# Graph block: neighbour sums, batch-norm MLP, edge-softmax attention, feed-forward network

A Trainium2 kernel in raw Bass, and a series of changes to it. Each change is traced through the code, then its result is given.

The kernel runs its parts one after another, each with its own semaphores; `clear()` zeroes and frees those in `part_sems` in front of an all-engine barrier. Inside a part every engine has its own program; `walk` peels the first two trips of `U = 4` steps, runs a `Fori` loop and peels the tail, and `back` gives the batch of a lagging stage. In `edges0` Pool gathers source rows, PE multiplies them by a same-destination mask, ACT copies the sums out of PSUM, Pool scatters them to `agg`, and SP sends the first and last row of each of a batch's `T` tiles of 128 edges aside. `edges1` does the same for attention with a running maximum, exponentials and denominators, and `joins0` and `joins1` combine the runs that cross tiles. Counting semaphores order the work inside a part, and many buffers have four slots, one per batch modulo 4.

## The inputs

The reference program's inputs, by name, type and shape:

~~~text
x: float32 [100000, 128]
src: int32 [50000]
dst: int32 [50000]
edge_attr_64: float32 [50000, 64]
L0_gnn_W1: float32 [128, 128]
L0_gnn_b1: float32 [128]
L0_gnn_gamma: float32 [128]
L0_gnn_beta: float32 [128]
L0_gnn_W2: float32 [128, 128]
L0_gnn_b2: float32 [128]
L0_gnn_eps: float32 []
L1_gnn_Wq: float32 [128, 128]
L1_gnn_bq: float32 [128]
L1_gnn_Wk: float32 [128, 128]
L1_gnn_bk: float32 [128]
L1_gnn_Wv: float32 [128, 128]
L1_gnn_bv: float32 [128]
L1_gnn_We: float32 [64, 128]
L1_gnn_Wskip: float32 [128, 128]
L1_gnn_bskip: float32 [128]
L1_gnn_g1: float32 [128]
L1_gnn_b1: float32 [128]
L1_gnn_g2: float32 [128]
L1_gnn_b2: float32 [128]
L1_gnn_Wf1: float32 [128, 512]
L1_gnn_bf1: float32 [512]
L1_gnn_Wf2: float32 [512, 128]
L1_gnn_bf2: float32 [128]
~~~

## The kernel

This version passes the check below. Parts that the changes do not touch are left out, as marked.

~~~python
from contextlib import ExitStack
import concourse.bass as bass
from concourse import mybir
ALU = mybir.AluOpType
ACT = mybir.ActivationFunctionType
F32 = mybir.dt.float32
BF16 = mybir.dt.bfloat16
I32 = mybir.dt.int32
U32 = mybir.dt.uint32
P = 128
D = 128
T = 4
B = T * P
H = 8
C = D // H
DE = 64
FF = 4 * D
U = 4
LN_EPS = 1e-5
BN_EPS = 1e-5
LOW = -1e30
PAD = 200000
SKIP = 1 << 20
def walk(eng, steps, lag, body):
    full = (steps - 1) // U
    if full <= 2:
        for i in range(steps + lag):
            body(i // U, i % U)
        return
    for i in range(2 * U):
        body(i // U, i % U)
    with eng.Fori(2, full) as j:
        for u in range(U):
            body(j, u)
    for i in range(full * U, steps + lag):
        body(i // U, i % U)
def back(j, u, lag):
    k = u - lag
    return j + k // U, k % U, j * U + k
def ready_values(eng, *values):
    return [v if isinstance(v, int) else eng.to_reg(v) for v in values]
def works(i, steps):
    return not isinstance(i, int) or 0 <= i < steps
def late(j, n=1):
    return not isinstance(j, int) or j >= n
def build(nc, x, src, dst, edge_attr, W1, gamma, beta, W2, b2, eps, Wq, bq, Wk, bk, Wv, bv, We, Wskip, bskip,
          g1, b1, g2, b2n, Wf1, bf1, Wf2, bf2, out):
    N = x.shape[0]
    E = src.shape[0]
    NB = -(-E // B)
    NG = -(-N // B)
    E_LAST = E - (NB - 1) * B
    N_LAST = N - (NG - 1) * B
    P_LAST = next(p for p in (128, 112, 96, 80, 64, 48, 32, 16) if N_LAST % p == 0 and N_LAST // p <= T)
    T_LAST = N_LAST // P_LAST
    NI = NB * T * 2
    CI = next(c for c in range(1, NI + 1) if NI % c == 0 and NI // c <= P)
    PI = NI // CI
    ZC = next(c for c in range(4096, 0, -1) if N % c == 0)
    agg = nc.dram_tensor("agg", [N, D], F32).ap()
    x1 = nc.dram_tensor("x1", [N, D], F32).ap()
    rows_side = nc.dram_tensor("rows_side", [2, NI, D], F32).ap()
    soft_side = nc.dram_tensor("soft_side", [NI, 2 * H], F32).ap()
    breaks = nc.dram_tensor("breaks", [NB, T, H, P + 1], F32).ap()
    keys = nc.dram_tensor("keys", [1, NI], F32).ap()
    key_rows = nc.dram_tensor("key_rows", [1, NI], I32).ap()
# ... lines 67 to 70 left out
    def group(dram, g):
        p, t = geometry(g)
        rows = dram[bass.ds(g * B, p * t), :] if not isinstance(g, int) else dram[g * B:g * B + p * t, :]
        return rows.rearrange("(p t) d -> p t d", t=t)
    with ExitStack() as ctx:
        def keep(name, shape, dt=F32):
            return ctx.enter_context(nc.sbuf_tensor(name, shape, dt))
        part_sems = []
        def sem(name):
            part_sems.append(nc.alloc_semaphore(name))
            return part_sems[-1]
        def clear():
            nc.clear_and_free_semaphores(part_sems[:])
            nc.all_engine_barrier()
            part_sems.clear()
        ident = keep("ident", [P, P])
        idx_cols = keep("idx_cols", [P, NB, 3, T], I32)
        dst_cols = keep("dst_cols", [P, NB, T])
        same_item = keep("same_item", [P, NI])
        count_item = keep("count_item", [P, NI])
# ... lines 91 to 120 left out
        with ExitStack() as part:
            def sb(name, shape, dt=F32):
                return part.enter_context(nc.sbuf_tensor(name, shape, dt))
            def ps(name, shape):
                return part.enter_context(nc.psum_tensor(name, shape, F32))
# ... lines 126 to 154 left out
            with nc.Block() as block:
# ... lines 156 to 213 left out
                def _(pool):
                    pool.memset(ident[:], 0.0).then_inc(s_id0, 1)
                    pool.memset(head_of[:], 1.0).then_inc(s_ho, 1)
                    pool.wait_ge(s_id0, 1)
                    pool.affine_select(out=ident[:], in_=ident[:], compare_op=ALU.not_equal, fill=1.0, base=0,
                                       pattern=[[-1, P]], channel_multiplier=1).then_inc(s_id, 1)
                    pool.wait_ge(s_ho, 1)
                    pool.affine_select(out=head_of[:], in_=head_of[:], compare_op=ALU.is_ge, fill=0.0, base=0,
                                       pattern=[[1, D]], channel_multiplier=-C).then_inc(s_ho, 1)
                    pool.wait_ge(s_ho, 2)
                    pool.affine_select(out=head_of[:], in_=head_of[:], compare_op=ALU.is_ge, fill=0.0, base=C - 1,
                                       pattern=[[-1, D]], channel_multiplier=C).then_inc(s_ho, 1)
                @block.vector
                def _(dve):
# ... lines 228 to 235 left out
                    dve.memset(brk[:], LOW).then_inc(s_mem, 1)
                    dve.wait_ge(s_idx, (6 if tail else 3) * 16)
                    for to, frm in ((dst_f, dst_i), (next_f, next_i), (src_f, src_i)):
                        dve.tensor_copy(to[:].rearrange("b t e -> b (t e)"), frm[:]).then_inc(s_f, 1)
                    dve.wait_ge(s_f, 3)
                    dve.tensor_tensor(eq[:], dst_f[:], next_f[:], ALU.is_equal).then_inc(s_eq, 1)
                    dve.wait_ge(s_eq, 1)
                    dve.scalar_tensor_tensor(out=row_f[:], in0=eq[:], scalar=float(SKIP), in1=dst_f[:],
# ... lines 244 to 256 left out
                    dve.tensor_scalar(brk[:, :, 1:P], eq[:, :, 0:P - 1], -1.0, -LOW, ALU.add, ALU.mult)\
                       .then_inc(s_brk, 1)
                    dve.tensor_copy(ends[:], dst_f[:, :, 0:P:P - 1]).then_inc(s_ends, 1)
                    dve.wait_ge(s_keyb, 16)
                    dve.memset(same_item[:], 0.0).then_inc(s_item, 1)
# ... lines 262 to 302 left out
                def _(pe):
                    pe.wait_ge(s_id, 1)
                    pe.wait_ge(s_eq, 6)
                    for n, table in enumerate((dst_f, src_f, row_f)):
                        for t in range(T):
                            mm = pe.transpose(turn[:, n, t * P:t * P + NB], table[:, t, :], ident[0:NB, 0:NB])
                        mm.then_inc(s_turn, 1)
                    pe.wait_ge(s_w, 16 * 38)
                    pe.transpose(turn[:, 3, 0:D], W1_l[:], ident[:])
                    pe.transpose(turn[:, 3, D:2 * D], W2_l[:], ident[:]).then_inc(s_turn, 1)
# ... lines 313 to 325 left out
        nodes1(nc, sem, NG, group, geometry, x1, agg, out, half, mid, root_d, ident, Wskip_s, Wf1_s, Wf2_s, onesB,
               bskip_3, bf2_3,
               g1_col, b1_col, bf1_col, g1_row, g2_row, b2n_row)
def scatter_rows(pool, dram, index, rows, last_row):
    return pool.indirect_dma_start(dram, bass.IndirectOffsetOnAxis(index, 0), rows, None,
                                   bounds_check=last_row, oob_is_err=False)
def gather_rows(pool, rows, dram, index, last_row):
    return pool.indirect_dma_start(rows, None, dram, bass.IndirectOffsetOnAxis(index, 0), bounds_check=last_row)
def prepare_batch(dve, i, u, idx, dst_f, idx_cols, dst_cols, idx_ready, dstf_ready):
    dve.tensor_copy(idx[:, u], idx_cols[:, bass.ds(i, 1)].rearrange("p b k t -> p (b k) t")).then_inc(idx_ready, 1)
    dve.tensor_copy(dst_f[:, u], dst_cols[:, bass.ds(i, 1)].rearrange("p b t -> p (b t)")).then_inc(dstf_ready, 1)
def side_rows(side, i, end):
    view = side.rearrange("(b t e) d -> b t e d", t=T, e=2)
    return view[bass.ds(i, 1), :, end, :]
def edges0(nc, sem, NB, NI, x, agg, side, ident, idx_cols, dst_cols, N):
    with ExitStack() as part:
        def sb(name, shape, dt=F32):
            return part.enter_context(nc.sbuf_tensor(name, shape, dt))
        idx = sb("e0_idx", [P, U, 3, T], I32)
        dst_f = sb("e0_dst_f", [P, U, T])
        rows = sb("e0_rows", [P, U, T, D])
        same = sb("e0_same", [P, U, T, P])
        sums = sb("e0_sums", [P, U, T, D])
        spread = part.enter_context(nc.psum_tensor("e0_spread", [P, 2, T, P], F32))
        total = part.enter_context(nc.psum_tensor("e0_total", [P, 2, T, D], F32))
        idx_ready, dstf_ready = sem("e0_idx_ready"), sem("e0_dstf_ready")
        spread_ready, same_ready = sem("e0_spread_ready"), sem("e0_same_ready")
        total_ready, sums_ready = sem("e0_total_ready"), sem("e0_sums_ready")
        begun = sem("e0_begun")
        gathered = [sem(f"e0_gathered{u}") for u in range(U)]
        scattered = [sem(f"e0_scattered{u}") for u in range(U)]
        sided = [sem(f"e0_sided{u}") for u in range(U)]
        with nc.Block() as block:
            @block.vector
            def _(dve):
                dve.memset(dst_f[:], 0.0).then_inc(begun, 1)
                dve.wait_ge(begun, 1)
                def body(j, u):
                    i = j * U + u
                    if works(i, NB):
                        if late(j):
                            dve.wait_ge(scattered[u], j * T * 16)
                        prepare_batch(dve, i, u, idx, dst_f, idx_cols, dst_cols, idx_ready, dstf_ready)
                    jb, ub, ib = back(j, u, 1)
                    if works(ib, NB):
                        dve.wait_ge(spread_ready, ib + 1)
                        dve.wait_ge(dstf_ready, ib + 1)
                        if late(jb):
                            dve.wait_ge(total_ready, ib - U + 1)
                        dve.tensor_tensor(same[:, ub], spread[:, ub % 2],
                                          dst_f[:, ub].unsqueeze(2).to_broadcast([P, T, P]),
                                          ALU.is_equal).then_inc(same_ready, 1)
                walk(dve, NB, 1, body)
            @block.tensor
            def _(pe):
                def body(j, u):
                    i = j * U + u
                    if works(i, NB):
                        pe.wait_ge(dstf_ready, i + 1)
                        if not isinstance(i, int) or i >= 2:
                            pe.wait_ge(same_ready, i - 1)
                        for t in range(T):
                            mm = pe.transpose(spread[:, u % 2, t, :], dst_f[:, u, t:t + 1].to_broadcast([P, P]),
                                              ident[:])
                        mm.then_inc(spread_ready, 1)
                    jb, ub, ib = back(j, u, 2)
                    if works(ib, NB):
                        pe.wait_ge(same_ready, ib + 1)
                        pe.wait_ge(gathered[ub], (jb + 1) * T * 16)
                        if not isinstance(ib, int) or ib >= 2:
                            pe.wait_ge(sums_ready, ib - 1)
                        for t in range(T):
                            mm = pe.matmul(total[:, ub % 2, t, :], same[:, ub, t, :], rows[:, ub, t, :],
                                           start=True, stop=True)
                        mm.then_inc(total_ready, 1)
                walk(pe, NB, 2, body)
            @block.scalar
            def _(act):
                def body(j, u):
                    i = j * U + u
                    act.wait_ge(total_ready, i + 1)
                    if late(j):
                        act.wait_ge(scattered[u], j * T * 16)
                        act.wait_ge(sided[u], j * 32)
                    act.activation(sums[:, u], total[:, u % 2], ACT.Copy).then_inc(sums_ready, 1)
                walk(act, NB, 0, body)
            @block.gpsimd
            def _(pool):
                last_row = pool.to_reg(N - 1)
                def body(j, u):
                    i = j * U + u
                    if works(i, NB):
                        now, free = ready_values(pool, i + 1, i - U + 1)
                        pool.wait_ge(begun, 1)
                        pool.wait_ge(idx_ready, now)
                        if late(j):
                            pool.wait_ge(total_ready, free)
                        for t in range(T):
                            gather_rows(pool, rows[:, u, t, :], x, idx[:, u, 0, t:t + 1].bitcast(U32), last_row)\
                                .then_inc(gathered[u], 16)
                    jb, ub, ib = back(j, u, 3)
                    if works(ib, NB):
                        (now,) = ready_values(pool, ib + 1)
                        pool.wait_ge(begun, 1)
                        pool.wait_ge(sums_ready, now)
                        for t in range(T):
                            scatter_rows(pool, agg, idx[:, ub, 2, t:t + 1].bitcast(U32), sums[:, ub, t, :], last_row)\
                                .then_inc(scattered[ub], 16)
                walk(pool, NB, 3, body)
                for u in range(U):
                    pool.wait_ge(scattered[u], len(range(u, NB, U)) * T * 16)
            @block.sync
            def _(sp):
                def body(j, u):
                    i = j * U + u
                    sp.wait_ge(sums_ready, i + 1)
                    for end, p in enumerate((0, P - 1)):
                        sp.dma_start(side_rows(side, i, end), sums[p:p + 1, u]).then_inc(sided[u], 16)
                walk(sp, NB, 0, body)
                for u in range(U):
                    sp.wait_ge(sided[u], len(range(u, NB, U)) * 32)
def joins0(nc, sem, NI, CI, PI, side, agg, ident, same_item, count_item, row_item, N):
    with ExitStack() as part:
        items = part.enter_context(nc.sbuf_tensor("j0_items", [PI, CI, D], F32))
        flat = part.enter_context(nc.sbuf_tensor("j0_flat", [D, NI], F32))
        run = part.enter_context(nc.sbuf_tensor("j0_run", [D, NI], F32))
        turn = part.enter_context(nc.psum_tensor("j0_turn", [P, CI, P], F32))
# ... lines 453 to 456 left out
            def _(sp):
                sp.dma_start(items[:], side.rearrange("(c p) d -> p c d", p=PI)).then_inc(s_in, 16)
            @block.tensor
            def _(pe):
                pe.wait_ge(s_in, 16)
                for c in range(CI):
                    mm = pe.transpose(turn[:, c, 0:PI], items[:, c, :], ident[0:PI, 0:PI])
                mm.then_inc(s_turn, 1)
                pe.wait_ge(s_flat, 2)
                for c in range(CI):
                    mm = pe.transpose(turn[0:PI, c, :], run[:, c * PI:(c + 1) * PI], ident[:])
                mm.then_inc(s_back, 1)
            @block.vector
            def _(dve):
                dve.wait_ge(s_turn, 1)
                dve.tensor_tensor(flat[:].rearrange("d (c p) -> d c p", p=PI), turn[:, :, 0:PI],
                                  count_item[:].rearrange("d (c p) -> d c p", p=PI), ALU.mult).then_inc(s_flat, 1)
                dve.wait_ge(s_flat, 1)
                dve.tensor_tensor_scan(run[:], same_item[:], flat[:], 0.0, ALU.mult, ALU.add).then_inc(s_flat, 1)
                dve.wait_ge(s_back, 1)
                dve.tensor_copy(items[:], turn[0:PI]).then_inc(s_rows, 1)
            @block.gpsimd
            def _(pool):
                pool.wait_ge(s_rows, 1)
                for c in range(CI):
                    scatter_rows(pool, agg, row_item[:, c:c + 1].bitcast(U32), items[:, c, :], N - 1)\
                        .then_inc(s_out, 16)
                pool.wait_ge(s_out, CI * 16)
def stats(nc, sem, NG, N, group, geometry, x, agg, eps1, half, W1T, gamma_col, beta_col, bn_scale, bn_shift,
          ident):
    with ExitStack() as part:
        def sb(name, shape, dt=F32):
            return part.enter_context(nc.sbuf_tensor(name, shape, dt))
# ... lines 490 to 499 left out
        G = part.enter_context(nc.psum_tensor("st_G", [D, 512], F32))
        M = part.enter_context(nc.psum_tensor("st_M", [D, 4, 512], F32))
        M_row = part.enter_context(nc.psum_tensor("st_row", [1, 512], F32))
# ... lines 503 to 506 left out
        with nc.Block() as block:
            @block.sync
            def _(sp):
                def body(j, u):
                    g = j * U + u
                    p, t = geometry(g)
                    if late(j):
                        sp.wait_ge(h_ready, g - U + 1)
                    sp.dma_start(xs[0:p, u, 0:t], group(x, g)).then_inc(x_in[u], 16)
                    sp.dma_start(ags[0:p, u, 0:t], group(agg, g)).then_inc(agg_in[u], 16)
                walk(sp, NG, 0, body)
            @block.vector
# ... lines 519 to 522 left out
                def body(j, u):
                    g = j * U + u
                    p, t = geometry(g)
                    dve.wait_ge(x_in[u], (j + 1) * 16)
                    dve.wait_ge(agg_in[u], (j + 1) * 16)
                    if late(j):
                        dve.wait_ge(h_used, g - U + 1)
                    dve.scalar_tensor_tensor(out=h[0:p, u, 0:t, 0:D], in0=xs[0:p, u, 0:t], scalar=eps1[0:p],
                                             in1=ags[0:p, u, 0:t], op0=ALU.mult, op1=ALU.add).then_inc(h_ready, 1)
# ... lines 532 to 549 left out
            def _(pool):
                pool.wait_ge(fin_d, 5)
                pool.tensor_tensor(small[:, 1:2], small[:, 0:1], half[:, 0:1], ALU.pow).then_inc(fin_g, 1)
            @block.tensor
            def _(pe):
                def body(j, u):
                    g = j * U + u
                    p, t = geometry(g)
                    pe.wait_ge(h_ready, g + 1)
                    for c in range(t):
                        first = isinstance(g, int) and g == 0 and c == 0
                        last = isinstance(g, int) and g == NG - 1 and c == t - 1
                        mm = pe.matmul(G[:, 0:D + 1], h[0:p, u, c, 0:D], h[0:p, u, c, :], start=first, stop=last)
                    mm.then_inc(h_used, 1)
                walk(pe, NG, 0, body)
                pe.wait_ge(fin_d, 1)
                pe.transpose(M_row[0:1, 0:D], gram[:, D:D + 1], ident[:]).then_inc(fin_p, 1)
                pe.wait_ge(fin_d, 2)
                pe.matmul(M[:, 0, 0:D], mean_row[:], mean_row[:], start=True, stop=True).then_inc(fin_p, 1)
                pe.wait_ge(fin_d, 3)
                pe.matmul(M[:, 1, 0:D], cov[:], W1T[:], start=True, stop=True).then_inc(fin_p, 1)
                pe.matmul(M[:, 3, 0:1], W1T[:], gram[:, D:D + 1], start=True, stop=True).then_inc(fin_p, 1)
                pe.wait_ge(fin_d, 4)
                pe.matmul(M[:, 2, 0:1], prod[:], ones[:], start=True, stop=True).then_inc(fin_p, 1)
class Norm:
    def __init__(self, part, nc, sem, name):
        def sb(what, last):
            return part.enter_context(nc.sbuf_tensor(f"{name}_{what}", [P, U, T] + last, F32))
# ... lines 578 to 613 left out
def nodes0(nc, sem, NG, group, geometry, x, agg, x1, eps1, half, mid, root_d, ident, W1T, W2T, bn_scale, bn_shift,
           onesB, b2_3):
    with ExitStack() as part:
        def sb(name, shape, dt=F32):
            return part.enter_context(nc.sbuf_tensor(name, shape, dt))
        def ps(name):
            return part.enter_context(nc.psum_tensor(name, [P, 2, T * P], F32))
# ... lines 621 to 635 left out
        with nc.Block() as block:
            @block.sync
            def _(sp):
                def body(j, u):
                    g = j * U + u
                    if works(g, NG):
                        p, t = geometry(g)
                        if late(j):
                            sp.wait_ge(y_ready, g - U + 1)
                        sp.dma_start(xs[0:p, u, 0:t], group(x, g)).then_inc(x_in[u], 16)
                        sp.dma_start(ags[0:p, u, 0:t], group(agg, g)).then_inc(agg_in[u], 16)
                    jb, ub, gb = back(j, u, 4)
                    if works(gb, NG):
                        p, t = geometry(gb)
                        sp.wait_ge(o_ready, gb + 1)
                        sp.dma_start(group(x1, gb), o[0:p, ub, 0:t]).then_inc(x1_out[ub], 16)
                walk(sp, NG, 4, body)
                for u in range(U):
                    sp.wait_ge(x1_out[u], len(range(u, NG, U)) * 16)
            @block.vector
            def _(dve):
                def body(j, u):
                    g = j * U + u
                    if works(g, NG):
                        p, t = geometry(g)
                        dve.wait_ge(x_in[u], (j + 1) * 16)
                        dve.wait_ge(agg_in[u], (j + 1) * 16)
                        if late(j):
                            dve.wait_ge(turned_ready, g - U + 1)
                        dve.scalar_tensor_tensor(out=h[0:p, u, 0:t], in0=xs[0:p, u, 0:t], scalar=eps1[0:p],
                                                 in1=ags[0:p, u, 0:t], op0=ALU.mult, op1=ALU.add)\
                           .then_inc(h_ready, 1)
                    jb, ub, gb = back(j, u, 3)
                    if works(gb, NG):
                        p, t = geometry(gb)
                        dve.wait_ge(lin2_ready, gb + 1)
                        if late(jb):
                            dve.wait_ge(o_ready, gb - U + 1)
                        dve.tensor_tensor(y[0:p, ub, 0:t], lin2[0:p, gb_parity(ub), 0:t * D].rearrange(
                            "p (t d) -> p t d", d=D), xs[0:p, ub, 0:t], ALU.add).then_inc(y_ready, 1)
                        norm_stats(dve, n1, y[:, ub], p, t, ub, gb, y_ready)
                    jb, ub, gb = back(j, u, 4)
                    if works(gb, NG):
                        p, t = geometry(gb)
                        if late(jb):
                            dve.wait_ge(x1_out[ub], jb * 16)
                        norm_apply(dve, n1, o[:, ub], y[:, ub], p, t, ub, gb, o_ready)
                walk(dve, NG, 4, body)
            @block.gpsimd
            def _(pool):
                def body(j, u):
                    g = j * U + u
                    p, t = geometry(g)
                    norm_root(pool, n1, p, t, u, g, half, mid, root_d)
                walk(pool, NG, 0, body)
            @block.scalar
            def _(act):
                def body(j, u):
                    g = j * U + u
                    if works(g, NG):
                        p, t = geometry(g)
                        act.wait_ge(turned_ready, g + 1)
                        if late(j):
                            act.wait_ge(lin1_ready, g - U + 1)
                        act.activation(hT[:, u, 0:t * p], turned[:, u % 2, 0:t * p], ACT.Copy)\
                           .then_inc(hT_ready, 1)
                    jb, ub, gb = back(j, u, 1)
                    if works(gb, NG):
                        p, t = geometry(gb)
                        act.wait_ge(lin1_ready, gb + 1)
                        if late(jb):
                            act.wait_ge(lin2_ready, gb - U + 1)
                        act.activation(rT[:, ub, 0:t * p], lin1[:, gb_parity(ub), 0:t * p], ACT.Relu,
                                       bias=bn_shift[:], scale=bn_scale[:]).then_inc(rT_ready, 1)
                walk(act, NG, 1, body)
            @block.tensor
            def _(pe):
                def body(j, u):
                    g = j * U + u
                    if works(g, NG):
# ... lines 716 to 719 left out
                        for c in range(t):
                            mm = pe.transpose(turned[:, u % 2, c * p:(c + 1) * p], h[0:p, u, c, :], ident[0:p, 0:p])
                        mm.then_inc(turned_ready, 1)
                    jb, ub, gb = back(j, u, 1)
                    if works(gb, NG):
# ... lines 725 to 746 left out
def edges1(nc, sem, NB, E_LAST, N, x1, agg, edge_attr, side, soft_side, breaks, ident, idx_cols, dst_cols,
           Wq_s, Wk_s, Wv_s, We_s, onesB, bq_3):
    TH = T * H
    with ExitStack() as part:
        def sb(name, shape, dt=F32):
            return part.enter_context(nc.sbuf_tensor(name, shape, dt))
        def ps(name, shape):
            return part.enter_context(nc.psum_tensor(name, shape, F32))
# ... lines 755 to 779 left out
        logitT_p = misc[0:TH, 0:P]
        top_p = misc[:, P:P + TH]
        den_p = misc[:, 2 * P:2 * P + TH]
        idx_ready, dstf_ready = sem("e1_idx_ready"), sem("e1_dstf_ready")
        xs_in = [sem(f"e1_xs_in{u}") for u in range(U)]
        xd_in = [sem(f"e1_xd_in{u}") for u in range(U)]
        ea_in = [sem(f"e1_ea_in{u}") for u in range(U)]
        brk_in = [sem(f"e1_brk_in{u}") for u in range(U)]
        scattered = [sem(f"e1_scattered{u}") for u in range(U)]
        sided = [sem(f"e1_sided{u}") for u in range(U)]
        begun = sem("e1_begun")
        ea_set, turned_ready, xT_ready = sem("e1_ea_set"), sem("e1_turned_ready"), sem("e1_xT_ready")
        kqv_ready, q_ready, qk_ready, logit_ready = sem("e1_kqv_ready"), sem("e1_q_ready"), sem("e1_qk_ready"), sem("e1_logit_ready")
        logitT_ready, run_ready, top_ready = sem("e1_logitT_ready"), sem("e1_run_ready"), sem("e1_top_ready")
        topT_ready, diff_ready, ex_ready = sem("e1_topT_ready"), sem("e1_diff_ready"), sem("e1_ex_ready")
        top_kept, spread_ready, same_ready = sem("e1_top_kept"), sem("e1_spread_ready"), sem("e1_same_ready")
        exv_ready, sums_ready, rden_ready, att_ready = sem("e1_exv_ready"), sem("e1_sums_ready"), sem("e1_rden_ready"), sem("e1_att_ready")
        den_kept = sem("e1_den_kept")
        with nc.Block() as block:
            @block.gpsimd
            def _(pool):
                last_row = pool.to_reg(N - 1)
                def body(j, u):
                    i = j * U + u
                    if works(i, NB):
                        now, free = ready_values(pool, i + 1, i - U + 1)
                        pool.wait_ge(begun, 1)
                        pool.wait_ge(idx_ready, now)
                        if late(j):
                            pool.wait_ge(turned_ready, free)
                        for t in range(T):
                            gather_rows(pool, xs[:, u, t, :], x1, idx[:, u, 0, t:t + 1].bitcast(U32), last_row)\
                                .then_inc(xs_in[u], 16)
                            gather_dst(pool, xd[:, u, t, :], x1, idx[:, u, 1, t:t + 1].bitcast(U32), last_row)\
                                .then_inc(xd_in[u], 16)
                    jb, ub, ib = back(j, u, 3)
                    if works(ib, NB):
                        (now,) = ready_values(pool, ib + 1)
                        pool.wait_ge(begun, 1)
                        pool.wait_ge(att_ready, now)
                        for t in range(T):
                            scatter_rows(pool, agg, idx[:, ub, 2, t:t + 1].bitcast(U32), att[:, ub, t, :], last_row)\
                                .then_inc(scattered[ub], 16)
                walk(pool, NB, 3, body)
                for u in range(U):
                    pool.wait_ge(scattered[u], len(range(u, NB, U)) * T * 16)
            @block.sync
            def _(sp):
                sp.wait_ge(ea_set, 1)
                def body(j, u):
                    i = j * U + u
                    if works(i, NB):
                        if late(j):
                            sp.wait_ge(turned_ready, i - U + 1)
                        if isinstance(i, int) and i == NB - 1:
                            full, rest = E_LAST // P, E_LAST % P
# ... lines 836 to 846 left out
                        if late(j):
                            sp.wait_ge(top_ready, i - U + 1)
                        sp.dma_start(brk[:, u], breaks[bass.ds(i, 1)].rearrange("b t h e -> (b t h) e"))\
                          .then_inc(brk_in[u], 16)
                    jb, ub, ib = back(j, u, 3)
                    if works(ib, NB):
                        sp.wait_ge(att_ready, ib + 1)
                        sp.wait_ge(den_kept, ib + 1)
                        sp.wait_ge(top_kept, ib + 1)
                        for end, p in enumerate((0, P - 1)):
                            sp.dma_start(side_rows(side, ib, end), att[p:p + 1, ub]).then_inc(sided[ub], 16)
                            sp.dma_start(side_rows(soft_side, ib, end), soft[p:p + 1, ub]).then_inc(sided[ub], 16)
                walk(sp, NB, 3, body)
                for u in range(U):
                    sp.wait_ge(sided[u], len(range(u, NB, U)) * 64)
            @block.scalar
            def _(act):
                def body(j, u):
                    i = j * U + u
                    if works(i, NB):
                        act.wait_ge(turned_ready, i + 1)
                        if not isinstance(i, int) or i >= 1:
                            act.wait_ge(kqv_ready, i)
                        act.activation(xsT[:], xsT_p[:], ACT.Copy)
                        act.activation(xdT[:], xdT_p[:], ACT.Copy)
                        act.activation(eaT[:], eaT_p[:], ACT.Copy).then_inc(xT_ready, 1)
                    jb, ub, ib = back(j, u, 1)
                    if works(ib, NB):
                        act.wait_ge(diff_ready, ib + 1)
                        if not isinstance(ib, int) or ib >= 1:
                            act.wait_ge(sums_ready, ib)
                        act.activation(ex[:], diff[:], ACT.Exp, scale=float(C) ** -0.5).then_inc(ex_ready, 1)
                    if works(i, NB):
                        act.wait_ge(kqv_ready, i + 1)
                        if not isinstance(i, int) or i >= 1:
                            act.wait_ge(qk_ready, i)
                        act.activation(q[:], q_p[:], ACT.Copy).then_inc(q_ready, 1)
                walk(act, NB, 1, body)
            @block.vector
            def _(dve):
                dve.memset(ea[:], 1.0).then_inc(ea_set, 1)
                dve.memset(xd[:], 0.0).then_inc(begun, 1)
                def body(j, u):
                    i = j * U + u
                    if works(i, NB):
                        if late(j):
                            dve.wait_ge(scattered[u], j * T * 16)
                        prepare_batch(dve, i, u, idx, dst_f, idx_cols, dst_cols, idx_ready, dstf_ready)
                    jb, ub, ib = back(j, u, 2)
                    if works(ib, NB):
                        dve.wait_ge(sums_ready, ib + 1)
                        dve.reciprocal(rden[:], den_p).then_inc(rden_ready, 1)
                        if late(jb):
                            dve.wait_ge(sided[ub], jb * 64)
                            dve.wait_ge(scattered[ub], jb * T * 16)
                        dve.tensor_copy(soft[:, ub, :, H:2 * H], den_p.rearrange("p (t h) -> p t h", h=H))\
                           .then_inc(den_kept, 1)
                        dve.wait_ge(rden_ready, ib + 1)
                        dve.tensor_tensor(att[:, ub].rearrange("p t (h c) -> p (t h) c", c=C),
                                          wide[:].rearrange("p t (h c) -> p (t h) c", c=C),
                                          rden[:].unsqueeze(2).to_broadcast([P, TH, C]), ALU.mult)\
                           .then_inc(att_ready, 1)
                    jb, ub, ib = back(j, u, 1)
                    if works(ib, NB):
# ... lines 911 to 920 left out
                        dve.tensor_tensor_scan(top[:, ::-1], brk[:, ub, 1:P + 1][:, ::-1], run[:, ::-1], LOW,
                                               ALU.add, ALU.max).then_inc(top_ready, 1)
                        dve.wait_ge(spread_ready, ib + 1)
                        dve.wait_ge(dstf_ready, ib + 1)
                        dve.tensor_tensor(same[:], wide[:], dst_f[:, ub].unsqueeze(2).to_broadcast([P, T, P]),
                                          ALU.is_equal).then_inc(same_ready, 1)
                        dve.wait_ge(topT_ready, ib + 1)
                        dve.tensor_tensor(diff[:], logit[:], top_p, ALU.subtract).then_inc(diff_ready, 1)
                        if late(jb):
                            dve.wait_ge(sided[ub], jb * 64)
                        dve.tensor_copy(soft[:, ub, :, 0:H], top_p.rearrange("p (t h) -> p t h", h=H))\
                           .then_inc(top_kept, 1)
                        dve.wait_ge(ex_ready, ib + 1)
                        dve.tensor_tensor(exv[:].rearrange("p t (h c) -> p (t h) c", c=C),
                                          v_p[:].rearrange("p (n c) -> p n c", c=C),
                                          ex[:].unsqueeze(2).to_broadcast([P, TH, C]), ALU.mult)\
                           .then_inc(exv_ready, 1)
                walk(dve, NB, 2, body)
            @block.tensor
            def _(pe):
                def body(j, u):
                    i = j * U + u
                    if works(i, NB):
# ... lines 944 to 949 left out
                        for t in range(T):
                            pe.transpose(xsT_p[:, t], xs[:, u, t], ident[:])
                            pe.transpose(xdT_p[:, t], xd[:, u, t], ident[:])
                            mm = pe.transpose(eaT_p[:, t], ea[:, u, t], ident[:])
                        mm.then_inc(turned_ready, 1)
                    jb, ub, ib = back(j, u, 1)
                    if works(ib, NB):
                        pe.wait_ge(logit_ready, ib + 1)
                        pe.transpose(logitT_p, logit[:], ident[:]).then_inc(logitT_ready, 1)
                        pe.wait_ge(dstf_ready, ib + 1)
                        if not isinstance(ib, int) or ib >= 1:
                            pe.wait_ge(att_ready, ib)
                            pe.wait_ge(den_kept, ib)
                        pe.wait_ge(top_ready, ib + 1)
                        for t in range(T):
                            mm = pe.transpose(wide[:, t, :], dst_f[:, ub, t:t + 1].to_broadcast([P, P]), ident[:])
                        mm.then_inc(spread_ready, 1)
                        pe.transpose(top_p, top[:], ident[0:TH, 0:TH]).then_inc(topT_ready, 1)
                        pe.wait_ge(exv_ready, ib + 1)
                        for t in range(T):
                            pe.matmul(wide[:, t, :], same[:, t, :], exv[:, t, :], start=True, stop=True)
                            mm = pe.matmul(den_p[:, t * H:(t + 1) * H], same[:, t, :], ex[:, t * H:(t + 1) * H],
                                           start=True, stop=True)
                        mm.then_inc(sums_ready, 1)
                    if works(i, NB):
                        pe.wait_ge(xT_ready, i + 1)
                        if not isinstance(i, int) or i >= 1:
                            pe.wait_ge(q_ready, i)
                        add_bias(pe, q_p[:], onesB, bq_3, P, T)
# ... lines 979 to 986 left out
                walk(pe, NB, 1, body)
def gather_dst(pool, rows, dram, index, last_row):
    return pool.indirect_dma_start(rows, None, dram, bass.IndirectOffsetOnAxis(index, 0), bounds_check=last_row,
                                   oob_is_err=False)
def joins1(nc, sem, NI, CI, PI, side, soft_side, agg, ident, same_item, count_item, row_item, head_of, N):
    with ExitStack() as part:
        def sb(name, shape, dt=F32):
            return part.enter_context(nc.sbuf_tensor(name, shape, dt))
# ... lines 995 to 1006 left out
        turn = part.enter_context(nc.psum_tensor("j1_turn", [P, 2, 2, 512], F32))
# ... lines 1008 to 1012 left out
        with nc.Block() as block:
            @block.sync
            def _(sp):
                sp.dma_start(items[:], side.rearrange("(c p) d -> p c d", p=PI)).then_inc(s_in, 16)
                sp.dma_start(soft[:], soft_side.rearrange("(c p) d -> p c d", p=PI)).then_inc(s_in, 16)
            @block.tensor
            def _(pe):
# ... lines 1020 to 1045 left out
            def _(act):
                act.wait_ge(s_v, 6)
                act.activation(w[:], w[:], ACT.Exp, scale=float(C) ** -0.5).then_inc(s_a, 1)
            @block.vector
            def _(dve):
                def halves(to, n, rows):
                    for k, (a, b) in enumerate(chunks):
                        last = dve.tensor_copy(to[:, a:b], turn[0:rows, n, k, 0:b - a])
# ... lines 1054 to 1073 left out
                dve.wait_ge(s_p, 1)
                halves(den_run, 1, D).then_inc(s_v, 1)
                dve.wait_ge(s_v, 10)
                dve.tensor_tensor(av[:], av[:], den_run[:], ALU.mult).then_inc(s_v, 1)
                dve.wait_ge(s_v, 11)
                dve.tensor_tensor_scan(num_run[:], same_item[:], av[:], 0.0, ALU.mult, ALU.add).then_inc(s_v, 1)
                dve.wait_ge(s_v, 12)
                dve.tensor_tensor_scan(av[:], same_item[:], den_run[:], 0.0, ALU.mult, ALU.add).then_inc(s_rt2, 1)
                dve.wait_ge(s_rt2, 2)
                dve.reciprocal(den_run[:], av[:]).then_inc(s_v, 1)
                dve.wait_ge(s_v, 13)
                dve.tensor_tensor(av[:], num_run[:], den_run[:], ALU.mult).then_inc(s_v, 1)
                for c in range(0, CI, 4):
# ... lines 1087 to 1091 left out
            def _(pool):
                for c in range(CI):
                    if c % 4 == 0:
                        pool.wait_ge(s_rows, c // 4 + 1)
                    scatter_rows(pool, agg, row_item[:, c:c + 1].bitcast(U32), items[:, c, :], N - 1)\
                        .then_inc(s_out, 16)
                pool.wait_ge(s_out, CI * 16)
def nodes1(nc, sem, NG, group, geometry, x1, agg, out, half, mid, root_d, ident, Wskip_s, Wf1_s, Wf2_s, onesB,
           bskip_3, bf2_3, g1_col, b1_col, bf1_col, g1_row, g2_row, b2n_row):
    F = FF // D
    with ExitStack() as part:
        def sb(name, shape, dt=F32):
            return part.enter_context(nc.sbuf_tensor(name, shape, dt))
        def ps(name, shape):
            return part.enter_context(nc.psum_tensor(name, shape, F32))
# ... lines 1107 to 1128 left out
        r_ready, o_ready = sem("n1_r_ready"), sem("n1_o_ready")
        def rows(psum, p, t):
            return psum[0:p, 0:t * D].rearrange("p (t d) -> p t d", d=D)
        with nc.Block() as block:
            @block.sync
            def _(sp):
                def body(j, u):
                    g = j * U + u
                    if works(g, NG):
                        p, t = geometry(g)
                        if late(j):
                            sp.wait_ge(xT_p_ready, g - U + 1)
                            sp.wait_ge(xb_ready, g - U + 1)
                            sp.wait_ge(y_ready, g - U + 1)
                        sp.dma_start(xs[0:p, u, 0:t], group(x1, g)).then_inc(x_in[u], 16)
                        sp.dma_start(ags[0:p, u, 0:t], group(agg, g)).then_inc(agg_in[u], 16)
                walk(sp, NG, 0, body)
            @block.tensor
# ... lines 1147 to 1311 left out
_INS = ['x', 'src', 'dst', 'edge_attr_64', 'L0_gnn_W1', 'L0_gnn_gamma', 'L0_gnn_beta', 'L0_gnn_W2', 'L0_gnn_b2',
# ... lines 1313 to 1315 left out
def kernel(**inputs):
# ... lines 1317 to 1321 left out
    for name in _INS:
# ... lines 1323 to 1326 left out
        args.append(nc.dram_tensor(f"in_{name}", a.shape, mybir.dt.from_np(a.dtype), kind="ExternalInput").ap())
    n = inputs['x'].shape[0]
    args.append(nc.dram_tensor("out_0", (n, D), F32, kind="ExternalOutput").ap())
# ... lines 1330 to 1333 left out
~~~

## The check

Each version is built for the chip and then run in the instruction-level simulator with its race detector on. The run must end, and the outputs must be finite and agree with the reference within bounds. A version can fail by a data race (a PSUM bank conflict among them), a semaphore race, a deadlock, NaN or inf, wrong values, a read of memory that it has not written, or a refusal by the build. The simulator fills memory that was never written with NaN and refuses most reads of bytes that still belong to an earlier tile.

## Change 1, to the kernel above

~~~diff
--- before.py
+++ after.py
@@ -415,11 +415,9 @@
                 def body(j, u):
                     i = j * U + u
                     if works(i, NB):
-                        now, free = ready_values(pool, i + 1, i - U + 1)
-                        pool.wait_ge(begun, 1)
-                        pool.wait_ge(idx_ready, now)
+                        pool.wait_ge(idx_ready, i + 1)
                         if late(j):
-                            pool.wait_ge(total_ready, free)
+                            pool.wait_ge(total_ready, i - U + 1)
                         for t in range(T):
                             gather_rows(pool, rows[:, u, t, :], x, idx[:, u, 0, t:t + 1].bitcast(U32), last_row)\
                                 .then_inc(gathered[u], 16)
~~~

The change makes the gather half of the Pool loop in `edges0` pass loop expressions straight to `wait_ge`, without `ready_values`, and drops its wait on `begun`. Two things are to be checked: whether `idx_ready` alone orders each gather after every write it depends on, and whether `wait_ge` on `idx_ready` and `total_ready` waits for the right count in every iteration of the `Fori` loop.

A gather of batch `i` reads `idx[:, u, 0, t:t + 1]` and writes `rows[:, u, t, :]`. `prepare_batch` writes `idx[:, u]` and increments `idx_ready` once a batch, so `idx_ready >= i + 1` needs the copies of batches 0 to `i`. `begun` counts only `dve.memset(dst_f[:], 0.0)`, and no gather touches `dst_f`. DVE itself still runs `dve.wait_ge(begun, 1)` before its first `prepare_batch`, so `idx_ready >= 1` implies `begun >= 1`. The old readers of `rows[:, u]` are the matmuls of batch `i - U`; the last of them gives `total_ready` its increment number `i - U + 1`, and matmuls complete in issue order.

In the peeled trips the counts are integers: batch 4 waits for `idx_ready` 5 and `total_ready` 1. In the `Fori` loop `i = j * U + u` is an expression of the trip: `j` = 2 and `u` = 1 give `i` = 9 and the counts 10 and 6. The other engines already wait on such expressions in their own `Fori` loops, as in `pe.wait_ge(dstf_ready, i + 1)`. Each gather waits for its own batch's counts.

Verdict: it passes the check.

Result: the version passed the check.

## Change 2, on top of change 1

~~~diff
--- before.py
+++ after.py
@@ -37,8 +37,6 @@
 def back(j, u, lag):
     k = u - lag
     return j + k // U, k % U, j * U + k
-def ready_values(eng, *values):
-    return [v if isinstance(v, int) else eng.to_reg(v) for v in values]
 def works(i, steps):
     return not isinstance(i, int) or 0 <= i < steps
 def late(j, n=1):
@@ -81,7 +79,6 @@
             return part_sems[-1]
         def clear():
             nc.clear_and_free_semaphores(part_sems[:])
-            nc.all_engine_barrier()
             part_sems.clear()
         ident = keep("ident", [P, P])
         idx_cols = keep("idx_cols", [P, NB, 3, T], I32)
@@ -351,15 +348,12 @@
         idx_ready, dstf_ready = sem("e0_idx_ready"), sem("e0_dstf_ready")
         spread_ready, same_ready = sem("e0_spread_ready"), sem("e0_same_ready")
         total_ready, sums_ready = sem("e0_total_ready"), sem("e0_sums_ready")
-        begun = sem("e0_begun")
         gathered = [sem(f"e0_gathered{u}") for u in range(U)]
         scattered = [sem(f"e0_scattered{u}") for u in range(U)]
         sided = [sem(f"e0_sided{u}") for u in range(U)]
         with nc.Block() as block:
             @block.vector
             def _(dve):
-                dve.memset(dst_f[:], 0.0).then_inc(begun, 1)
-                dve.wait_ge(begun, 1)
                 def body(j, u):
                     i = j * U + u
                     if works(i, NB):
@@ -411,7 +405,6 @@
                 walk(act, NB, 0, body)
             @block.gpsimd
             def _(pool):
-                last_row = pool.to_reg(N - 1)
                 def body(j, u):
                     i = j * U + u
                     if works(i, NB):
@@ -419,15 +412,13 @@
                         if late(j):
                             pool.wait_ge(total_ready, i - U + 1)
                         for t in range(T):
-                            gather_rows(pool, rows[:, u, t, :], x, idx[:, u, 0, t:t + 1].bitcast(U32), last_row)\
+                            gather_rows(pool, rows[:, u, t, :], x, idx[:, u, 0, t:t + 1].bitcast(U32), N - 1)\
                                 .then_inc(gathered[u], 16)
                     jb, ub, ib = back(j, u, 3)
                     if works(ib, NB):
-                        (now,) = ready_values(pool, ib + 1)
-                        pool.wait_ge(begun, 1)
-                        pool.wait_ge(sums_ready, now)
+                        pool.wait_ge(sums_ready, ib + 1)
                         for t in range(T):
-                            scatter_rows(pool, agg, idx[:, ub, 2, t:t + 1].bitcast(U32), sums[:, ub, t, :], last_row)\
+                            scatter_rows(pool, agg, idx[:, ub, 2, t:t + 1].bitcast(U32), sums[:, ub, t, :], N - 1)\
                                 .then_inc(scattered[ub], 16)
                 walk(pool, NB, 3, body)
                 for u in range(U):
@@ -785,7 +776,6 @@
         brk_in = [sem(f"e1_brk_in{u}") for u in range(U)]
         scattered = [sem(f"e1_scattered{u}") for u in range(U)]
         sided = [sem(f"e1_sided{u}") for u in range(U)]
-        begun = sem("e1_begun")
         ea_set, turned_ready, xT_ready = sem("e1_ea_set"), sem("e1_turned_ready"), sem("e1_xT_ready")
         kqv_ready, q_ready, qk_ready, logit_ready = sem("e1_kqv_ready"), sem("e1_q_ready"), sem("e1_qk_ready"), sem("e1_logit_ready")
         logitT_ready, run_ready, top_ready = sem("e1_logitT_ready"), sem("e1_run_ready"), sem("e1_top_ready")
@@ -793,30 +783,27 @@
         top_kept, spread_ready, same_ready = sem("e1_top_kept"), sem("e1_spread_ready"), sem("e1_same_ready")
         exv_ready, sums_ready, rden_ready, att_ready = sem("e1_exv_ready"), sem("e1_sums_ready"), sem("e1_rden_ready"), sem("e1_att_ready")
         den_kept = sem("e1_den_kept")
+        xd_set = sem("e1_xd_set")
         with nc.Block() as block:
             @block.gpsimd
             def _(pool):
-                last_row = pool.to_reg(N - 1)
+                pool.wait_ge(xd_set, 1)
                 def body(j, u):
                     i = j * U + u
                     if works(i, NB):
-                        now, free = ready_values(pool, i + 1, i - U + 1)
-                        pool.wait_ge(begun, 1)
-                        pool.wait_ge(idx_ready, now)
+                        pool.wait_ge(idx_ready, i + 1)
                         if late(j):
-                            pool.wait_ge(turned_ready, free)
+                            pool.wait_ge(turned_ready, i - U + 1)
                         for t in range(T):
-                            gather_rows(pool, xs[:, u, t, :], x1, idx[:, u, 0, t:t + 1].bitcast(U32), last_row)\
+                            gather_rows(pool, xs[:, u, t, :], x1, idx[:, u, 0, t:t + 1].bitcast(U32), N - 1)\
                                 .then_inc(xs_in[u], 16)
-                            gather_dst(pool, xd[:, u, t, :], x1, idx[:, u, 1, t:t + 1].bitcast(U32), last_row)\
+                            gather_dst(pool, xd[:, u, t, :], x1, idx[:, u, 1, t:t + 1].bitcast(U32), N - 1)\
                                 .then_inc(xd_in[u], 16)
                     jb, ub, ib = back(j, u, 3)
                     if works(ib, NB):
-                        (now,) = ready_values(pool, ib + 1)
-                        pool.wait_ge(begun, 1)
-                        pool.wait_ge(att_ready, now)
+                        pool.wait_ge(att_ready, ib + 1)
                         for t in range(T):
-                            scatter_rows(pool, agg, idx[:, ub, 2, t:t + 1].bitcast(U32), att[:, ub, t, :], last_row)\
+                            scatter_rows(pool, agg, idx[:, ub, 2, t:t + 1].bitcast(U32), att[:, ub, t, :], N - 1)\
                                 .then_inc(scattered[ub], 16)
                 walk(pool, NB, 3, body)
                 for u in range(U):
@@ -883,7 +870,7 @@
             @block.vector
             def _(dve):
                 dve.memset(ea[:], 1.0).then_inc(ea_set, 1)
-                dve.memset(xd[:], 0.0).then_inc(begun, 1)
+                dve.memset(xd[:], 0.0).then_inc(xd_set, 1)
                 def body(j, u):
                     i = j * U + u
                     if works(i, NB):
@@ -958,10 +945,10 @@
                         if not isinstance(ib, int) or ib >= 1:
                             pe.wait_ge(att_ready, ib)
                             pe.wait_ge(den_kept, ib)
-                        pe.wait_ge(top_ready, ib + 1)
                         for t in range(T):
                             mm = pe.transpose(wide[:, t, :], dst_f[:, ub, t:t + 1].to_broadcast([P, P]), ident[:])
                         mm.then_inc(spread_ready, 1)
+                        pe.wait_ge(top_ready, ib + 1)
                         pe.transpose(top_p, top[:], ident[0:TH, 0:TH]).then_inc(topT_ready, 1)
                         pe.wait_ge(exv_ready, ib + 1)
                         for t in range(T):
~~~

The change removes the barrier in `clear()`, `ready_values`, `last_row`, `begun` and the `edges0` memset of `dst_f`, adds `xd_set`, and moves the `top_ready` wait below the `wide` transposes. Two things are to be checked: whether no engine can touch a cleared semaphore's next use before the clearing is complete, and whether the `wide` transposes need nothing that the `top_ready` wait ordered.

`sem` adds every semaphore of a part to `part_sems`, and `clear()` zeroes and frees them, so a later part's `sem(...)` can be handed the same hardware semaphore. `edges0` takes 18 of them, `sums_ready` among them. The zeroing is work in an instruction stream, and the Trainium skill (Trainium Architecture — The Big Picture) says that each engine has its own stream and that they synchronize only through semaphores. `nc.all_engine_barrier()` was the line in `clear()` that made all engines come after the zeroing.

SP's first instruction in `edges0` is `sp.wait_ge(sums_ready, i + 1)` with `i` = 0, a wait for 1, and nothing in front of it orders it after the clear. With an old count still there it passes before ACT has written `sums`. If the zero lands after ACT's increment, the count stays one short and the last wait, for `NB`, is never met. This is a semaphore race.

The `wide` transposes read `dst_f`, covered by `dstf_ready`, and `ident`, which PE waited for in the first part with `pe.wait_ge(s_id, 1)`, and overwrite what `att_ready` shows as read. `top` is read only behind the moved wait, so that place holds.

Verdict: it fails with a semaphore race.

Result: the version failed with a semaphore race.

~~~text
SemaphoreRace: SP (I-1154) waits for semaphore $105 e0_sums_ready >= 1 but is not ordered after Pool (I-299) (cleared it to 0), which can make it false again: on hardware the wait may pass before that, after it, or never.
~~~

## Change 3, to the kernel above

~~~diff
--- before.py
+++ after.py
@@ -425,11 +425,9 @@
                                 .then_inc(gathered[u], 16)
                     jb, ub, ib = back(j, u, 3)
                     if works(ib, NB):
-                        (now,) = ready_values(pool, ib + 1)
-                        pool.wait_ge(begun, 1)
-                        pool.wait_ge(sums_ready, now)
+                        pool.wait_ge(sums_ready, ib + 1)
                         for t in range(T):
-                            scatter_rows(pool, agg, idx[:, ub, 2, t:t + 1].bitcast(U32), sums[:, ub, t, :], last_row)\
+                            scatter_rows(pool, agg, idx[:, ub, 2, t:t + 1].bitcast(U32), sums[:, ub, t, :], N - 1)\
                                 .then_inc(scattered[ub], 16)
                 walk(pool, NB, 3, body)
                 for u in range(U):
~~~

The change makes the scatter half of the Pool loop in `edges0` wait on `sums_ready` with a loop expression, drops its `begun` wait, and passes `N - 1` instead of `last_row`. Two things are to be checked: whether `sums_ready` and the earlier waits order each scatter after the writes of `sums` and `idx`, and whether an integer bound inside the `Fori` loop limits the rows as the register did.

`sums[:, ub]` is written by `act.activation(sums[:, u], total[:, u % 2], ACT.Copy)`, one instruction a batch, which increments `sums_ready`; a count of `ib + 1` covers batch `ib`. `idx[:, ub, 2]` comes from the same `prepare_batch` copy as `idx[:, ub, 0]`, and Pool waited for `idx_ready` at `ib + 1` before it issued that batch's gathers, three steps earlier. DVE and ACT rewrite `idx` and `sums` only after `scattered[u]` reaches `j * T * 16`, 64 a trip. `begun` covers the memset of `dst_f`, which no scatter reads. In the loop, `j` = 2 and `u` = 0 give `ub` = 1 and `ib` = 5, and the wait is for 6.

`N` is `x.shape[0]`, an integer fixed when the kernel is built, and `last_row` was `pool.to_reg(N - 1)`, set once and not changed in the loop. `scatter_rows` hands its argument to `bounds_check` with `oob_is_err=False`, and `joins0` and `joins1` call it with the plain integer `N - 1`. Every trip therefore uses the limit `N - 1`, the one that the register held.

Verdict: it passes the check.

Result: the version passed the check.

## Change 4, on top of change 1

~~~diff
--- before.py
+++ after.py
@@ -37,8 +37,6 @@
 def back(j, u, lag):
     k = u - lag
     return j + k // U, k % U, j * U + k
-def ready_values(eng, *values):
-    return [v if isinstance(v, int) else eng.to_reg(v) for v in values]
 def works(i, steps):
     return not isinstance(i, int) or 0 <= i < steps
 def late(j, n=1):
@@ -351,15 +349,12 @@
         idx_ready, dstf_ready = sem("e0_idx_ready"), sem("e0_dstf_ready")
         spread_ready, same_ready = sem("e0_spread_ready"), sem("e0_same_ready")
         total_ready, sums_ready = sem("e0_total_ready"), sem("e0_sums_ready")
-        begun = sem("e0_begun")
         gathered = [sem(f"e0_gathered{u}") for u in range(U)]
         scattered = [sem(f"e0_scattered{u}") for u in range(U)]
         sided = [sem(f"e0_sided{u}") for u in range(U)]
         with nc.Block() as block:
             @block.vector
             def _(dve):
-                dve.memset(dst_f[:], 0.0).then_inc(begun, 1)
-                dve.wait_ge(begun, 1)
                 def body(j, u):
                     i = j * U + u
                     if works(i, NB):
@@ -423,9 +418,7 @@
                                 .then_inc(gathered[u], 16)
                     jb, ub, ib = back(j, u, 3)
                     if works(ib, NB):
-                        (now,) = ready_values(pool, ib + 1)
-                        pool.wait_ge(begun, 1)
-                        pool.wait_ge(sums_ready, now)
+                        pool.wait_ge(sums_ready, ib + 1)
                         for t in range(T):
                             scatter_rows(pool, agg, idx[:, ub, 2, t:t + 1].bitcast(U32), sums[:, ub, t, :], last_row)\
                                 .then_inc(scattered[ub], 16)
@@ -785,7 +778,6 @@
         brk_in = [sem(f"e1_brk_in{u}") for u in range(U)]
         scattered = [sem(f"e1_scattered{u}") for u in range(U)]
         sided = [sem(f"e1_sided{u}") for u in range(U)]
-        begun = sem("e1_begun")
         ea_set, turned_ready, xT_ready = sem("e1_ea_set"), sem("e1_turned_ready"), sem("e1_xT_ready")
         kqv_ready, q_ready, qk_ready, logit_ready = sem("e1_kqv_ready"), sem("e1_q_ready"), sem("e1_qk_ready"), sem("e1_logit_ready")
         logitT_ready, run_ready, top_ready = sem("e1_logitT_ready"), sem("e1_run_ready"), sem("e1_top_ready")
@@ -793,18 +785,18 @@
         top_kept, spread_ready, same_ready = sem("e1_top_kept"), sem("e1_spread_ready"), sem("e1_same_ready")
         exv_ready, sums_ready, rden_ready, att_ready = sem("e1_exv_ready"), sem("e1_sums_ready"), sem("e1_rden_ready"), sem("e1_att_ready")
         den_kept = sem("e1_den_kept")
+        xd_set = sem("e1_xd_set")
         with nc.Block() as block:
             @block.gpsimd
             def _(pool):
                 last_row = pool.to_reg(N - 1)
+                pool.wait_ge(xd_set, 1)
                 def body(j, u):
                     i = j * U + u
                     if works(i, NB):
-                        now, free = ready_values(pool, i + 1, i - U + 1)
-                        pool.wait_ge(begun, 1)
-                        pool.wait_ge(idx_ready, now)
+                        pool.wait_ge(idx_ready, i + 1)
                         if late(j):
-                            pool.wait_ge(turned_ready, free)
+                            pool.wait_ge(turned_ready, i - U + 1)
                         for t in range(T):
                             gather_rows(pool, xs[:, u, t, :], x1, idx[:, u, 0, t:t + 1].bitcast(U32), last_row)\
                                 .then_inc(xs_in[u], 16)
@@ -812,9 +804,7 @@
                                 .then_inc(xd_in[u], 16)
                     jb, ub, ib = back(j, u, 3)
                     if works(ib, NB):
-                        (now,) = ready_values(pool, ib + 1)
-                        pool.wait_ge(begun, 1)
-                        pool.wait_ge(att_ready, now)
+                        pool.wait_ge(att_ready, ib + 1)
                         for t in range(T):
                             scatter_rows(pool, agg, idx[:, ub, 2, t:t + 1].bitcast(U32), att[:, ub, t, :], last_row)\
                                 .then_inc(scattered[ub], 16)
@@ -883,7 +873,7 @@
             @block.vector
             def _(dve):
                 dve.memset(ea[:], 1.0).then_inc(ea_set, 1)
-                dve.memset(xd[:], 0.0).then_inc(begun, 1)
+                dve.memset(xd[:], 0.0).then_inc(xd_set, 1)
                 def body(j, u):
                     i = j * U + u
                     if works(i, NB):
~~~

The change removes `ready_values`, both `begun` semaphores and the `edges0` memset of `dst_f`, and has Pool wait once on a new `xd_set` before its `edges1` loop. Two things are to be checked: whether every element of `dst_f` read in `edges0` is written by `prepare_batch` first, and whether the single `xd_set` wait orders every gather into `xd` after the memset.

`dst_f` in `edges0` has the shape `[P, U, T]`. Its readers are PE's `spread` transposes, behind `pe.wait_ge(dstf_ready, i + 1)`, and the `is_equal` on DVE, behind `dve.wait_ge(dstf_ready, ib + 1)`. `prepare_batch` writes `dst_f[:, u]` whole, `P` by `T` values from `dst_cols`, and only then increments `dstf_ready`. Batch `i` reads slot `u` alone, so each element read comes from its own batch's copy and none from the memset. The slot is refilled after `scattered[u]` reaches `j * T * 16`; the scatters of the earlier batch follow its `sums`, `total`, `same` and `spread`, so its reads are over.

In `edges1`, `dve.memset(xd[:], 0.0)` fills all four slots and takes `xd_set` from 0 to 1, and no step of the loop lowers it. `pool.wait_ge(xd_set, 1)` stands before `walk(pool, NB, 3, body)`, and a DMA is issued only after the waits in front of it on its sequencer. Every `gather_dst` therefore follows the memset, and later refills also wait for `turned_ready` at `i - U + 1`. The scatters touch `att` and `idx`, covered by `att_ready` and `idx_ready`.

Verdict: it passes the check.

Result: the version passed the check.
